# A change to a kernel

A Trainium2 kernel in raw Bass. Each change is traced through the code before it is run; then its result is given, and at the end why.

## The inputs

The reference program's inputs, by name, type and shape:

~~~text
x: float32 [6250, 64]
src: int32 [206250]
dst: int32 [206250]
edge_attr_16: float32 [206250, 16]
edge_attr_32: float32 [206250, 32]
L0_gnn_W1: float32 [80, 64]
L0_gnn_b1: float32 [64]
L0_gnn_Wres: float32 [64, 64]
L0_gnn_bres: float32 [64]
L1_gnn_Wq0: float32 [64, 64]
L1_gnn_bq0: float32 [64]
L1_gnn_Wk0: float32 [64, 64]
L1_gnn_bk0: float32 [64]
L1_gnn_Wv0: float32 [64, 64]
L1_gnn_bv0: float32 [64]
L1_gnn_We0: float32 [32, 64]
L1_gnn_Ws0: float32 [64, 64]
L1_gnn_bs0: float32 [64]
L1_gnn_Wq1: float32 [64, 64]
L1_gnn_bq1: float32 [64]
L1_gnn_Wk1: float32 [64, 64]
L1_gnn_bk1: float32 [64]
L1_gnn_Wv1: float32 [64, 64]
L1_gnn_bv1: float32 [64]
L1_gnn_We1: float32 [32, 64]
L1_gnn_Ws1: float32 [64, 64]
L1_gnn_bs1: float32 [64]
L1_gnn_Wq2: float32 [64, 64]
L1_gnn_bq2: float32 [64]
L1_gnn_Wk2: float32 [64, 64]
L1_gnn_bk2: float32 [64]
L1_gnn_Wv2: float32 [64, 64]
L1_gnn_bv2: float32 [64]
L1_gnn_We2: float32 [32, 64]
L1_gnn_Ws2: float32 [64, 64]
L1_gnn_bs2: float32 [64]
L1_gnn_prelu_a: float32 []
~~~

## The kernel

This version passes the check below. Parts that the changes do not touch are left out, as marked.

~~~python
import numpy as np
from contextlib import ExitStack
# ... lines 3 to 8 stand in the diff
ALU = mybir.AluOpType
ACT = mybir.ActivationFunctionType
AX = mybir.AxisListType
BIG = 2.0 ** 99
EPS = 1e-5
T = 8
BE = 128 * T
BIAS = 6
W = 42
SL = 4
LAST = T - 1
class Sizes:
    def __init__(self, n, e):
        self.n = n
        self.e = e
        self.blocks = -(-e // BE)
        self.blocks += self.blocks % 2
        self.tiles = -(-(n + 1 + W) // 256) * 2
        self.nc = self.tiles * 128
        self.idle = n + 1
# ... lines 29 to 45 left out
    def value(self):
        return self.i * 3 + self.c
def gnn_program(nc, z, a):
    ctx = ExitStack()
    with ctx:
        build(nc, z, a, ctx)
def build(nc, z, a, ctx):
    B, NCOL, NT, SM = z.blocks, z.nc, z.tiles, z.smax
    N = z.n
    QUADS = z.quads
    order_q = list(range(QUADS - 2)) + [QUADS - 1, QUADS - 2]
    PIECE = [QUADS // 3, QUADS // 3, QUADS - 2 * (QUADS // 3)]
    FROM = [0, PIECE[0], PIECE[0] + PIECE[1]]
    KG = -(-SM // 4)
    def sb(name, shape, dt=F32):
        return ctx.enter_context(nc.sbuf_tensor(name, shape, dt))
    def pb(name, shape, dt=F32):
        return ctx.enter_context(nc.psum_tensor(name, shape, dt))
    def sem(name):
        return ctx.enter_context(nc.semaphore(name))
# ... lines 66 to 72 stand in the diff
    bd16 = sb("bd16", [128, T * 64])
    wn = sb("wn", [128, 4, 256])
    bd32 = sb("bd32", [128, 3, 256])
    pra = sb("pra", [128, 1])
    dn = sb("dn", [128, 2, 4, 2])
    ident = sb("ident", [128, 128])
    cmat = sb("cmat", [128, W])
    cmb = sb("cmb", [128, W], BF16)
    idb = sb("idb", [128, 128], BF16)
    e0 = sb("e0", [64, 1])
    f0 = sb("f0", [128, 1])
    bf = sb("bf", [128, SM])
    pmi = sb("pmi", [128, 1], I32)
    pmf = sb("pmf", [128, 5])
    bfp = sb("bfp", [128, SM])
    tbl = sb("tbl", [128, SM, 2], I32)
    ntr = sb("ntr", [128, 1], I32)
    pcol = sb("pcol", [128, 2, 2])
    ones = sb("ones", [128, 128])
    stg = sb("stg", [128, SL, 4, 64])
    stq = sb("stq", [128, SL, 4, 192], BF16)
    rq = sb("rq", [128, 2, 4, 64])
    spare_cols = [0]
    def scratch(parts, a, b, dt=F32):
        c0 = spare_cols[0]
        spare_cols[0] += a * b
        v = KVS[0:parts, :, :].rearrange("p t c -> p (t c)")[:, c0:c0 + a * b]
        v = v if dt is F32 else v.bitcast(dt)
        return v.rearrange("p (a b) -> p a b", a=a)
    fl, flf = scratch(1, 2, B, I32), scratch(1, 2, B)
    wi, wf = scratch(1, 2, B, I32), scratch(1, 4, B)
    pe_, n3 = scratch(1, 4, B + 1), scratch(1, 2, SM)
    cmp_, dlh = scratch(128, 2, SM), scratch(128, 2, 128)
    ioi, iof = scratch(128, 1, SM, I32)[:, 0, :], scratch(128, 1, SM)[:, 0, :]
    Gall = sb("Gall", [128, 3 * T * 128])
    G = [Gall[:, 128 * T * u:128 * T * u + 128 * T].rearrange("p (j c) -> p j c", c=128) for u in range(3)]
    dwide = Gall[:, 0:B * T].bitcast(I32)
# ... lines 110 to 116 stand in the diff
    ioW = sb("ioW", [128, W])
    ioq = sb("ioq", [128, 4], I32)
    sdn = [sb(f"sdn{u}", [128, 3 * T], I32) for u in range(3)]
    ea = [sb(f"ea{u}", [128, 256]) for u in range(3)]
    dr = [sb(f"dr{u}", [16, 128], I32) for u in range(3)]
    qw = [sb(f"qw{u}", [128, 64], BF16) for u in range(3)]
    O = [sb(f"O{u}", [128, T, W]) for u in range(3)]
    Ob = [sb(f"Ob{u}", [128, T, W], BF16) for u in range(3)]
    db = [sb(f"db{u}", [128, T * 128], I16) for u in range(3)]
    OTs = [sb(f"OTs{u}", [128, T, 128], BF16) for u in range(3)]
    kj = sb("kj", [128, T, 64])
    vj = [sb(f"vj{u}", [128, T, 64]) for u in range(3)]
    vals = [sb(f"vals{u}", [128, T, 66]) for u in range(3)]
    al = [sb(f"al{u}", [128, 2 * T]) for u in range(3)]
    tb = [sb(f"tb{u}", [16, 128]) for u in range(3)]
    flg = [sb(f"flg{u}", [16, 128]) for u in range(3)]
    Fs = sb("Fs", [16, 128])
    fw = [sb(f"fw{u}", [128, T, 8], BF16) for u in range(3)]
    cont = [sb(f"cont{u}", [128, 1]) for u in range(3)]
    cr = sb("cr", [128, 8], BF16)
# ... lines 137 to 156 left out
    pG = pb("pG", [128, 512])
# ... lines 158 to 164 left out
    pPick = pG[:, :].rearrange("p (i c) -> p i c", i=4)
    pSumY = pY[:, 256:256 + W]
    pFac = pG[0:66, 64:65]
    pFacS = pS[0:66, 200:201]
    pFacY = pY[0:66, 200:201]
    def dram(name, shape, dt=F32):
        return nc.dram_tensor(name, shape, dt, kind="Internal").ap()
    PT = dram("PT", [NCOL, 192], BF16)
    D16 = dram("D16", [B, BE], I16)
    K16 = dram("K16", [4 * KG, 128], I16)
    KV = [dram(f"KV{l}", [NCOL, 128]) for l in range(3)]
    QT = [dram(f"QT{l}", [NCOL, 192], BF16) for l in range(3)]
    def place(names):
        return {n: k + 1 for k, n in enumerate(names)}
# ... lines 179 to 188 left out
    su_V, su_P, su_G, su_A = sem("setup_V"), sem("setup_P"), sem("setup_G"), sem("setup_A")
# ... lines 190 to 192 left out
    pSV = place(["bd16", "bd32", "cmb", "idb", "iof", "flf", "span", "spanf", "guess", "guessf", "rest",
                 "under", "over1", "zero", "one", "windows", "fix", "windows1", "scan", "delta", "step", "step0", "pcol", "f0", "cmp0", "dlh0", "cmp1", "dlh1",
                 "base", "base1", "over", "base2", "tbase", "tblock", "n0", "n1", "n2", "ntr", "me0", "onb",
                 "cb", "cbh0", "cbh1", "rowf", "rowf4", "row1", "row2", "row12", "rowin", "thirds", "below", "third", "rowbase", "narrow", "iop", "quads", "quads1", "quads2", "prow", "srcT", "ioW", "ioq"] + [f"qz{u}" for u in range(3)]
                + [f"flg{u}" for u in range(3)] + [f"one{u}" for u in range(3)])
    pSP = place(["t0", "d0", "t1", "d1", "f0", "s0", "s1", "g0", "g1"])
    pSG = place(["ident0", "cmat0", "e00", "ones", "wn0", "ident", "cmat", "e0", "row", "iota"])
    idle = float(z.idle)
    def sync_setup(e):
        e.dma_start(dwide, a["dr"].rearrange("b j p -> (b j p)").rearrange("(p c) -> p c", p=128)).then_inc(s_dw, 16)
        e.dma_start(XR[:, :, :], a["x"].rearrange("(t p) c -> p t c", p=128)).then_inc(s_x, 16)
        e.wait_ge(su_V, pSV["bd32"])
        e.wait_ge(su_G, pSG["wn0"])
        e.dma_start(wn[0:64, 0, 128:192], a["W1"][0:64, :]).then_inc(s_w, 16)
        e.dma_start(wn[64:65, 0, 128:192], row(a["b1"], 1)).then_inc(s_w, 16)
        e.dma_start(wn[0:64, 0, 192:256], a["Wres"]).then_inc(s_w, 16)
        e.dma_start(wn[64:65, 0, 192:256], row(a["bres"], 1)).then_inc(s_w, 16)
        for j in range(T):
            e.dma_start(bd16[16 * j:16 * j + 16, 64 * j:64 * j + 64], a["W1"][64:80, :]).then_inc(s_w, 16)
        for l in range(3):
            for m, c in enumerate("kvqs"):
                e.dma_start(wn[0:64, l + 1, 64 * m:64 * m + 64], a[f"W{c}{l}"]).then_inc(s_w, 16)
                e.dma_start(wn[64:65, l + 1, 64 * m:64 * m + 64], row(a[f"b{c}{l}"], 1)).then_inc(s_w, 16)
            for j in range(4):
                e.dma_start(bd32[32 * j:32 * j + 32, l, 64 * j:64 * j + 64], a[f"We{l}"]).then_inc(s_w, 16)
        e.wait_ge(su_V, pSV["narrow"])
        e.dma_start(D16.rearrange("b m -> (b m)").rearrange("(p c) -> p c", p=128), dnarrow).then_inc(s_dn, 16)
        e.dma_start(pra[:, :], a["prelu"].rearrange("(a m) -> a m", a=1).to_broadcast([128, 1])).then_inc(s_w, 16)
# ... lines 221 to 228 stand in the diff
        e.memset(cmat[:, :], 0.0).then_inc(su_G, 1)
        e.memset(e0[:, :], 0.0).then_inc(su_G, 1)
        e.memset(ones[:, :], 1.0).then_inc(su_G, 1)
        e.memset(wn[:, :, :], 0.0).then_inc(su_G, 1)
        e.wait_ge(su_G, pSG["ones"])
        e.affine_select(out=ident[:, :], in_=ident[:, :], compare_op=ALU.not_equal, fill=1.0,
                        base=0, pattern=[[-1, 128]], channel_multiplier=1).then_inc(su_G, 1)
        e.affine_select(out=cmat[:, :], in_=cmat[:, :], compare_op=ALU.not_equal, fill=1.0,
                        base=-127, pattern=[[128, W]], channel_multiplier=1).then_inc(su_G, 1)
        e.affine_select(out=e0[:, :], in_=e0[:, :], compare_op=ALU.not_equal, fill=1.0,
                        base=0, pattern=[[1, 1]], channel_multiplier=1).then_inc(su_G, 1)
        e.iota(pmi[:, :], pattern=[[0, 1]], base=0, channel_multiplier=1).then_inc(su_G, 1)
        e.iota(ioi[:, :], pattern=[[1, SM]], base=0, channel_multiplier=0).then_inc(su_G, 1)
    def vector_setup(e):
        e.memset(bd16[:, :], 0.0).then_inc(su_V, 1)
        e.memset(bd32[:, :, :], 0.0).then_inc(su_V, 1)
        e.wait_ge(su_G, pSG["iota"])
        e.tensor_copy(cmb[:, :], cmat[:, :]).then_inc(su_V, 1)
        e.tensor_copy(idb[:, :], ident[:, :]).then_inc(su_V, 1)
# ... lines 248 to 250 left out
        e.tensor_tensor(wi[:, 0, :], fl[:, 1, :], fl[:, 0, :], ALU.subtract).then_inc(su_V, 1)
# ... lines 252 to 266 left out
        e.wait_ge(su_V, pSV["one"])
        e.tensor_tensor(pe_[:, 0, 0:B], wf[:, 1, :], wf[:, 3, :], ALU.add).then_inc(su_V, 1)
        e.wait_ge(su_V, pSV["windows"])
        e.tensor_tensor(pe_[:, 0, 0:B], pe_[:, 0, 0:B], wf[:, 2, :], ALU.subtract).then_inc(su_V, 1)
# ... lines 271 to 279 left out
        e.tensor_tensor(pe_[:, 0, 0:B - 1], pe_[:, 2, 1:B], pe_[:, 2, 0:B - 1], ALU.subtract).then_inc(su_V, 1)
# ... lines 281 to 286 left out
        for k in range(2):
            e.tensor_scalar(cmp_[0:HB, k, :], iof[0:HB, :], pcol[0:HB, 0, k:k + 1], None,
                            ALU.is_ge).then_inc(su_V, 1)
            e.tensor_scalar(dlh[0:HB, k, :], ones[0:HB, :], pcol[0:HB, 1, k:k + 1], None,
# ... lines 291 to 293 left out
        e.scalar_tensor_tensor(bf[:, :], iof[:, :], float(W), pG[:, 0:SM], ALU.mult, ALU.add).then_inc(su_V, 1)
# ... lines 295 to 335 left out
        for k, q in enumerate(order_q):
# ... lines 337 to 349 left out
    def tensor_setup(e):
        e.wait_ge(su_V, pSV["step0"])
        e.wait_ge(su_G, pSG["iota"])
        for k in range(2):
            e.matmul(pQ[0:HB, k:k + 1], pe_[:, 1, 1 + k:B + 1:2], ones[0:1, 0:1],
                     start=True, stop=True).then_inc(su_P, 1)
            e.matmul(pQ[0:HB, 2 + k:3 + k], pe_[:, 0, k:B:2], ones[0:1, 0:1],
                     start=True, stop=True).then_inc(su_P, 1)
        e.matmul(pQ[:, 4:5], ones[0:1, :], flf[:, 0, 0:1], start=True, stop=True).then_inc(su_P, 1)
        e.wait_ge(su_V, pSV["dlh1"])
        for k in range(2):
            e.matmul(pS[:, 0:SM], ones[0:HB, :], cmp_[0:HB, k, :],
                     start=k == 0, stop=k == 1).then_inc(su_P, 1)
        for k in range(2):
            e.matmul(pG[:, 0:SM], dlh[0:HB, k, :], cmp_[0:HB, k, :],
# ... lines 365 to 373 left out
    def tensor_keys(e):
        for g in range(4):
            p = e.transpose(pG[0:KG, 128 * g:128 * g + 128], srcT[:, KG * g:KG * g + KG], ident[:, :])
        p.then_inc(key_P, 1)
    def vector_keys(e):
        e.wait_ge(key_P, 1)
        e.tensor_copy(key_i, pG[0:KG, :]).then_inc(key_V, 1)
        e.wait_ge(key_V, 1)
        e.tensor_scalar(key_hi, key_i, 9, 7, ALU.logical_shift_right, ALU.logical_shift_left).then_inc(key_V, 1)
        e.tensor_scalar(key_lo, key_i, 127, None, ALU.bitwise_and).then_inc(key_V, 1)
        e.wait_ge(key_V, 3)
        e.tensor_tensor(key_n, key_hi, key_lo, ALU.add).then_inc(key_V, 1)
    NG = -(-NT // 4)
    tiles_of = [min(4, NT - 4 * c) for c in range(NG)]
    PART = 4
    parts = [(c, min(c + PART, NG)) for c in range(0, NG, PART)]
    s_kv = [sem(f"kv_landed{k}") for k in range(SL)]
    s_qt = [sem(f"q_landed{k}") for k in range(SL)]
    kv_stored, qt_stored = [0] * SL, [0] * SL
    def node_phase(name, kind, w, H, kv, qt):
        own = {k: sem(f"{name}_{k}") for k in "VPAG"}
        norm = kind in ("first", "mean")
        folds = kind != "first"
        tables = kind != "last"
# ... lines 398 to 409 stand in the diff
                       range(*parts[n - 1]) if n else ()) for n in range(len(parts) + 1)]
        elif tables:
            rounds = [([c] if c < NG else [], [c - 1] if 1 <= c <= NG else [], [c - 2] if c >= 2 else [])
                      for c in range(NG + 2)]
        else:
            rounds = [(range(*p), (), ()) for p in parts]
        late = range(NG) if kv is not None else ()
        fold_V = ["den", "rcp", "avg", "val"] + {"mid": ["neg", "act"]}.get(kind, ["xr"])
        end_V = fold_V[-1]
        norm_V = ["sum", "mean", "cen", "sq", "ssq", "var", "rstd", "nrm"]
        col_bank = (pE[2], pY)
        kv_bank = (pE[0], pE[1])
        q_bank = (pQ, pE[0] if kv is None else pE[2])
        q_P, q_A, q_V = ["qs"], ["qf", "sk", "hi"], ["rr", "mi", "lo"]
# ... lines 424 to 430 stand in the diff
            if norm:
                for c in co:
                    oP += [("tr", c)]
                    oA += [("col", c)]
                if fo:
                    oV += [(o, n) for o in norm_V]
                    oA += [("std", n)]
            if tables and not norm:
                for c in co:
                    oP += [("tr", c)]
                    oA += [("col", c)]
            for c in ta:
                if kv is not None:
                    oP += [("mm", c)]
                    oA += [("ev", c)]
                else:
                    oP += [(o, c) for o in q_P]
                    oA += [(o, c) for o in q_A]
# ... lines 449 to 456 stand in the diff
        def cells(c):
            return slice(4 * c, 4 * c + tiles_of[c])
        def cover(c, j):
            return slice(512 * c + 128 * j, 512 * c + 128 * j + 128)
        def tensor(e, ready, between=None):
            for s, v in ready:
                e.wait_ge(s, v)
            for n, (fo, co, ta) in enumerate(rounds):
                if folds:
                    for c in fo:
                        fold_P(e, c)
                if tables:
                    for c in co:
                        columns_P(e, c)
                for c in ta:
                    if kv is not None:
                        rows_P(e, c)
                    else:
                        query_P(e, c)
            if between is not None:
                between(e)
            for c in late:
                query_P(e, c)
        def fold_P(e, c):
            ra = (pS, pG)[c % 2]
            if c >= 2:
                e.wait_ge(own["V"], pV["avg", c - 2])
            for j in range(tiles_of[c]):
                p = e.transpose(ra[:, rows * j:rows * j + rows], acc[0:rows, cover(c, j)], ident[0:rows, 0:rows])
            p.then_inc(own["P"], 1)
        def columns_P(e, c):
            if norm:
                e.wait_ge(own["V"], pV["nrm", round_of(c)])
            else:
                e.wait_ge(own["V"], pV[end_V, c])
            if c >= 2:
                e.wait_ge(own["A"], pA["col", c - 2])
            if norm:
                for j in range(tiles_of[c]):
                    p = e.transpose(col_bank[c % 2][0:64, 128 * j:128 * j + 128], WK[:, 4 * c + j, :], ident[:, :])
            else:
                for h in range(tiles_of[c] // 2):
                    two = WK[:, 4 * c + 2 * h:4 * c + 2 * h + 2, :].rearrange("p t c -> p (t c)")
                    p = e.transpose(col_bank[c % 2][:, 128 * h:128 * h + 128], two, ident[:, :])
# ... lines 501 to 506 stand in the diff
                p = e.matmul(kv_bank[c % 2][:, 128 * j:128 * j + 128], hT[:, cover(c, j)], wn[:, w, 0:128],
                             start=True, stop=True)
            p.then_inc(own["P"], 1)
        def query_P(e, c):
            e.wait_ge(own["A"], pA["col", c])
            if c >= 2:
                e.wait_ge(own["A"], pA["sk", c - 2])
            for j in range(tiles_of[c]):
                p = e.matmul(q_bank[c % 2][:, 128 * j:128 * j + 128], hT[:, cover(c, j)], wn[:, w, 128:256],
                             start=True, stop=True)
            p.then_inc(own["P"], 1)
        def scalar(e, ready):
            for s, v in ready:
                e.wait_ge(s, v)
            for n, (fo, co, ta) in enumerate(rounds):
                if norm:
                    for c in co:
                        columns_A(e, c)
                    if fo:
                        ts = slice(4 * fo[0], min(4 * fo[-1] + 4, NT))
                        e.wait_ge(own["V"], pV["var", n])
                        e.activation(st[:, 2, ts], st[:, 1, ts], ACT.Sqrt).then_inc(own["A"], 1)
                if tables and not norm:
                    for c in co:
                        columns_A(e, c)
                for c in ta:
                    if kv is not None:
                        rows_A(e, c)
                    else:
# ... lines 536 to 541 stand in the diff
                e.activation(hT[0:64, 512 * c:512 * c + 128 * tiles_of[c]],
                             col_bank[c % 2][0:64, 0:128 * tiles_of[c]], func).then_inc(own["A"], 1)
                return
            h2 = tiles_of[c] // 2
            cols = hT[0:64, 512 * c:512 * c + 256 * h2].rearrange("p (h k n) -> p h k n", h=h2, k=2)
            halves = [col_bank[c % 2][64 * k:64 * k + 64, 0:128 * h2].rearrange("p (h n) -> p h n", h=h2)
                      for k in range(2)]
            e.activation(cols[:, :, 0, :], halves[0], func)
            e.activation(cols[:, :, 1, :], halves[1], func).then_inc(own["A"], 1)
        def rows_A(e, c):
            m = tiles_of[c]
# ... lines 553 to 558 stand in the diff
            if c >= SL:
                e.wait_ge(own["V"], pV["lo", c - SL])
            e.wait_ge(own["P"], pP["qs", c])
            e.activation(stg[:, g, 0:m, :], both[:, :, 0:64], ACT.Copy).then_inc(own["A"], 1)
            e.activation(SQ[:, cells(c), :], both[:, :, 64:128], ACT.Copy).then_inc(own["A"], 1)
            if before_qt[c]:
                e.wait_ge(s_qt[g], before_qt[c])
            e.wait_ge(own["A"], pA["qf", c])
            e.activation(stq[:, g, 0:m, 0:64], stg[:, g, 0:m, :], ACT.Copy).then_inc(own["A"], 1)
        def sync(e, between=None):
            if kv is not None:
                for c in range(NG):
                    e.wait_ge(own["A"], pA["ev", c])
                    e.dma_start(kv[512 * c:512 * c + 128 * tiles_of[c], :].rearrange("(t p) c -> p t c", p=128),
                                KVS[:, cells(c), :]).then_inc(s_kv[c % SL], 16)
            if between is not None:
                between(e)
            for c in range(NG):
                e.wait_ge(own["V"], pV["lo", c])
                e.dma_start(qt[512 * c:512 * c + 128 * tiles_of[c], :].rearrange("(t p) c -> p t c", p=128),
                            stq[:, c % SL, 0:tiles_of[c], :]).then_inc(s_qt[c % SL], 16)
# ... lines 580 to 585 stand in the diff
                e.wait_ge(s, v)
            for n, (fo, co, ta) in enumerate(rounds):
                if folds:
                    for c in fo:
                        fold_V_ops(e, c)
                if norm and fo:
                    norm_V_ops(e, n, fo)
                if kv is None:
                    for c in ta:
                        query_V(e, c)
            if between is not None:
# ... lines 597 to 602 stand in the diff
            den = dn[:, u, 0:m, 0:H]
            val, skip, xr = WK[:, cells(c), :], SQ[:, cells(c), :], XR[:, cells(c), :]
            e.wait_ge(own["P"], pP["ftr", c])
            e.tensor_scalar(den, pr[:, :, 64:64 + H], 1.0 if kind == "mean" else 1e-16, None,
                            ALU.max if kind == "mean" else ALU.add).then_inc(own["V"], 1)
            e.wait_ge(own["V"], pV["den", c])
            e.reciprocal(den, den).then_inc(own["V"], 1)
            e.wait_ge(own["V"], pV["rcp", c])
            e.tensor_tensor(
                val.rearrange("p t (h c) -> p t h c", h=H), pr[:, :, 0:64].rearrange("p t (h c) -> p t h c", h=H),
                den.unsqueeze(3).to_broadcast([128, m, H, 64 // H]), ALU.mult).then_inc(own["V"], 1)
            e.wait_ge(own["V"], pV["avg", c])
            e.tensor_tensor(val, val, skip, ALU.add).then_inc(own["V"], 1)
            e.wait_ge(own["V"], pV["val", c])
            if kind == "mean":
                e.scalar_tensor_tensor(xr, val, 0.0, xr, ALU.max, ALU.add).then_inc(own["V"], 1)
            elif kind == "last":
                e.tensor_tensor(xr, xr, val, ALU.add).then_inc(own["V"], 1)
            else:
                e.tensor_scalar(skip, val, 0.0, pra[:, 0:1], ALU.min, ALU.mult).then_inc(own["V"], 1)
                e.wait_ge(own["V"], pV["neg", c])
                e.scalar_tensor_tensor(val, val, 0.0, skip, ALU.max, ALU.add).then_inc(own["V"], 1)
        def norm_V_ops(e, n, fo):
            ts = slice(4 * fo[0], min(4 * fo[-1] + 4, NT))
            wide = [st[:, k, ts].unsqueeze(2).to_broadcast([128, ts.stop - ts.start, 64]) for k in range(4)]
            if folds:
                e.wait_ge(own["V"], pV[end_V, fo[-1]])
            e.tensor_reduce(st[:, 0, ts], XR[:, ts, :], AX.X, ALU.add).then_inc(own["V"], 1)
            e.wait_ge(own["V"], pV["sum", n])
            e.tensor_scalar(st[:, 0, ts], st[:, 0, ts], 1.0 / 64, None, ALU.mult).then_inc(own["V"], 1)
            e.wait_ge(own["V"], pV["mean", n])
            e.tensor_tensor(WK[:, ts, :], XR[:, ts, :], wide[0], ALU.subtract).then_inc(own["V"], 1)
            e.wait_ge(own["V"], pV["cen", n])
            e.tensor_tensor(SQ[:, ts, :], WK[:, ts, :], WK[:, ts, :], ALU.mult).then_inc(own["V"], 1)
            e.wait_ge(own["V"], pV["sq", n])
            e.tensor_reduce(st[:, 1, ts], SQ[:, ts, :], AX.X, ALU.add).then_inc(own["V"], 1)
            e.wait_ge(own["V"], pV["ssq", n])
            e.tensor_scalar(st[:, 1, ts], st[:, 1, ts], 1.0 / 64, EPS, ALU.mult, ALU.add).then_inc(own["V"], 1)
            e.wait_ge(own["A"], pA["std", n])
            e.reciprocal(st[:, 3, ts], st[:, 2, ts]).then_inc(own["V"], 1)
            e.wait_ge(own["V"], pV["rstd", n])
            e.tensor_tensor(WK[:, ts, :], WK[:, ts, :], wide[3], ALU.mult).then_inc(own["V"], 1)
        def query_V(e, c):
            g, m4 = c % SL, tiles_of[c]
            hi, lo, mi = (stq[:, g, 0:m4, 64 * k:64 * k + 64] for k in range(3))
            rr = rq[:, c % 2, 0:m4, :]
            e.wait_ge(own["A"], pA["hi", c])
            e.tensor_tensor(rr, stg[:, g, 0:m4, :], hi, ALU.subtract).then_inc(own["V"], 1)
            e.wait_ge(own["V"], pV["rr", c])
# ... lines 652 to 657 stand in the diff
                    kv_tables=list(zip(s_kv, kv_stored)), q_tables=list(zip(s_qt, qt_stored)),
                    parts=[(own["V"], v) for v in part_end])
    spare = sem("spare")
    def edge_pass(name, kind, l, heads, qtab, kvtab, eat):
        H, C = heads, 64 // heads
        scale = 1.0 / float(np.sqrt(np.float32(C)))
        att = kind == "att"
        AR = 64 + H
        if att:
            order = {
                "V": ["A sel", "A kj", "A vj", "B fhi", "B fm", "B flo", "B cr", "Z OT", "A prod", "A alpha", "C d1", "C d",
                      "Z cont", "Z last", "A flag", "A O", "Z oh", "B X", "B Mhi", "B Mm", "B Mlo", "B df", "C vals",
                      "D facc", "D acc", "A scan"],
                "P": ["B Fb", "A q", "D agg7", "B Mn", "Z e", "A aT", "A gp", "B Me"],
                "A": ["A tb", "C w", "C wide", "A lb", "A Ob", "B fb", "B fbw"],
            }
        else:
            order = {
                "V": ["C acc", "Z src", "Z O", "Z OT"],
# ... lines 677 to 690 left out
        pos = {k: {o[2:]: n for n, o in enumerate(order[k])} for k in order}
# ... lines 692 to 697 left out
        sums = [pSumY, pSumY, pSumY] if att else [pG, pQ, pY]
# ... lines 699 to 726 left out
        def v_O(e, s):
# ... lines 728 to 730 left out
            return e.scalar_tensor_tensor(
                O[u][:, :, :], sdn[u][:, T:2 * T].unsqueeze(2).to_broadcast([128, T, W]),
                bf[:, bass.ds(s.value(), 1)],
                columns.unsqueeze(1).to_broadcast([128, T, W]), ALU.subtract, ALU.is_equal)
# ... lines 735 to 748 left out
        def v_cont(e, s):
            u, before = s.slot, (s - 1).slot
            if isinstance(s.i, int) and s.i == 0 and s.c == 0:
                return e.memset(cont[u][:, :], 0.0)
            return e.tensor_scalar(cont[u][:, :], sdn[before][:, 2 * T - 1:2 * T],
# ... lines 754 to 756 left out
        def v_sel(e, s, inc, n):
            u = s.slot
            to = G[u][:, LAST, :]
# ... lines 760 to 762 left out
            e.tensor_tensor(msk[:, :], ioq[:, :], quarter[:, :].to_broadcast([128, 4]),
# ... lines 764 to 773 left out
        def v_oh(e, s):
            k = (s.slot - pick_slot) % 3
            m, f = PIECE[k], FROM[k]
            if k == 0:
                e.wait_ge(s_k, s.times(16, 16 * (2 - first_pick // 3)))
            return e.scalar_tensor_tensor(
                oh[s.slot][:, 0:m, :], kb[:, :].unsqueeze(1).to_broadcast([128, m, 128]), prow[:, 0:1],
                pQd[:, f:f + m].unsqueeze(2).to_broadcast([128, m, 128]), ALU.subtract, ALU.is_equal)
        def v_kj(e, s):
# ... lines 783 to 789 left out
            return e.tensor_tensor(kj[:, :, :].rearrange("p (h x j) c -> p h x j c", h=2, x=2), G[u][:, :, 0:64].rearrange("p (h x j) c -> p h x j c", h=2, x=2), pEtiles[u], ALU.add)
        def v_vj(e, s):
            u = s.slot
            return e.tensor_tensor(vj[u][:, :, :].rearrange("p (h x j) c -> p h x j c", h=2, x=2), G[u][:, :, 64:128].rearrange("p (h x j) c -> p h x j c", h=2, x=2), pEtiles[u], ALU.add)
# ... lines 794 to 802 left out
        def v_flag(e, s):
            u = s.slot
            after(e, "A", "tb", s)
            return e.tensor_tensor(flg[u][0:H * T, 1:128], tb[u][0:H * T, 0:127], tb[u][0:H * T, 1:128],
                                   ALU.subtract)
# ... lines 808 to 813 left out
        def masked(e, s, out):
            return e.tensor_tensor(out, pFb[:, 0:H * T].rearrange("p (h j) -> p j h", h=H),
                                   lm[s.slot][:, :].unsqueeze(2).to_broadcast([128, T, H]), ALU.mult)
# ... lines 817 to 821 left out
        def v_flo(e, s):
            u = s.slot
            after(e, "V", "fm", s)
            return e.tensor_tensor(fw[u][:, :, H:2 * H], fm[:, :, 0:H], fw[u][:, :, 0:H], ALU.subtract)
# ... lines 826 to 838 left out
        def v_Mlo(e, s):
            after(e, "V", "Mm", s)
            return e.tensor_tensor(Mb[:, H:2 * H], Mm[:, 0:H], Mb[:, 0:H], ALU.subtract)
        def v_df(e, s):
            return e.tensor_tensor(df[:, 0:H], X[:, 0:H, T], Mm[:, 0:H], ALU.subtract)
        def v_d1(e, s):
            u = s.slot
            return e.tensor_tensor(d1[:, :, 0:H], al[u][:, 0:H * T].rearrange("p (h j) -> p j h", h=H),
                                   pme[:, :, 0:H], ALU.subtract)
        def v_d(e, s):
            after(e, "V", "d1", s)
            return e.tensor_tensor(dd[:, :, 0:H], d1[:, :, 0:H], pme[:, :, H:2 * H], ALU.subtract)
        def weights(s):
            return pE[(s + 1).slot][:, 0:H * T].rearrange("p (j h) -> p j h", h=H)
        def v_vals(e, s):
            u = s.slot
            after(e, "A", "wide", s)
            return e.tensor_tensor(
                vals[u][:, :, 0:64].rearrange("p j (h c) -> p j h c", h=H),
                vj[u][:, :, :].rearrange("p j (h c) -> p j h c", h=H),
                weights(s).unsqueeze(3).to_broadcast([128, T, H, C]), ALU.mult)
        clipped = "the setup clips every entry of the table to this range"
# ... lines 861 to 930 left out
        def p_aT(e, s):
# ... lines 932 to 934 left out
            return e.transpose(pAT[0:H * T, :], al[u][:, 0:H * T], ident[:, :])
        def p_Fb(e, s):
            after(e, "V", "scan", s)
            hold(e)
            return e.transpose(pFb[:, 0:H * T], Fs[0:H * T, :], ident[0:H * T, 0:H * T])
# ... lines 940 to 953 left out
            u = s.slot
            if j == 0:
                after(e, "V", "Mlo", s)
                hold(e)
            return e.matmul(pme[:, j, :], OTs[u][0:W, j, :], Mb[:, 0:3 * H],
                            start=True, stop=True)
        def p_agg(e, s, j, out=None):
            u = s.slot
            if j == 0 and not att:
                after(e, "A", "relu", s)
            out = sums[u] if out is None else out
            return e.matmul(out[0:AR, 0:W], vals[u][:, j, 0:AR], O[u][:, j, :], start=j == 0, stop=j == T - 1)
        def p_gp(e, s):
            k = (s.slot - pick_slot) % 3
            after(e, "V", "oh", s)
            hold(e)
            if k == 0 and picks(s):
                after(e, "V", "sel", s)
                hold(e)
# ... lines 973 to 981 stand in the diff
        def a_tb(e, s):
            u = s.slot
            rows_for(e, s)
            return e.activation(tb[u][0:H * T, :], dr[u][0:H * T, :], ACT.Identity, scale=BIG)
        def a_lb(e, s):
            u = s.slot
            after(e, "V", "O", s)
            return e.activation(fw[u][:, :, 2 * H:3 * H], lm[u][:, :].unsqueeze(2).to_broadcast([128, T, H]),
                                ACT.Copy, scale=BIG)
        def a_Ob(e, s):
            u = s.slot
            return e.activation(Ob[u][:, :, :], O[u][:, :, :], ACT.Copy)
        def a_fb(e, s):
            after(e, "V", "df", s)
            return e.activation(
                fb[s.slot][:, 0:64].rearrange("p (h c) -> p h c", h=H),
                df[:, 0:H].unsqueeze(2).to_broadcast([W, H, C]), ACT.Exp, scale=scale)
        def a_fbw(e, s):
            return e.activation(fb[s.slot][:, 64:64 + H], df[:, 0:H], ACT.Exp, scale=scale)
# ... lines 1001 to 1019 left out
        bank = {3: pG, 2: pE[2], 1: pE[0], 0: pE[1]}
        fac_at = {k: bank[k][0:66, 64:65] for k in (3, 2, 1)}
        def vector_drain(e, n):
# ... lines 1023 to 1034 left out
            e.tensor_tensor(kj[:, 0:TT, :].rearrange("p (h x j) c -> p h x j c", h=HT, x=2),
                            G[s0.slot][:, 0:TT, 0:64].rearrange("p (h x j) c -> p h x j c", h=HT, x=2),
                            pEtiles[s0.slot][:, 0:HT], ALU.add).then_inc(dV, 1)
            e.tensor_tensor(vj[s0.slot][:, 0:TT, :].rearrange("p (h x j) c -> p h x j c", h=HT, x=2),
                            G[s0.slot][:, 0:TT, 64:128].rearrange("p (h x j) c -> p h x j c", h=HT, x=2),
# ... lines 1040 to 1110 left out
        def weigh_tail(e, s):
            u = s.slot
            return e.tensor_tensor(
                vals[u][:, 0:TT, 0:64].rearrange("p j (h c) -> p j h c", h=H),
                vj[u][:, 0:TT, :].rearrange("p j (h c) -> p j h c", h=H),
                vals[u][:, 0:TT, 64:64 + H].unsqueeze(3).to_broadcast([128, TT, H, C]), ALU.mult)
        def split_flo(e, s):
            u = s.slot
            return e.tensor_tensor(fw[u][:, :, H:2 * H], fm[:, :, 0:H], fw[u][:, :, 0:H], ALU.subtract)
        def minus(e):
            return e.tensor_tensor(dd[:, :, 0:H], d1[:, :, 0:H], pme[:, :, H:2 * H], ALU.subtract)
        def flags(e, s):
            u = s.slot
            return e.tensor_tensor(flg[u][0:H * T, 1:128], tb[u][0:H * T, 0:127], tb[u][0:H * T, 1:128],
                                   ALU.subtract)
        def one_hot(e, s):
            u = s.slot
            return e.scalar_tensor_tensor(
                O[u][:, :, :], sdn[u][:, T:2 * T].unsqueeze(2).to_broadcast([128, T, W]),
                bf[:, bass.ds(s.value(), 1)],
                ioW[:, :].unsqueeze(1).to_broadcast([128, T, W]), ALU.subtract, ALU.is_equal)
        def weigh(e, s):
            u = s.slot
            return e.tensor_tensor(
                vals[u][:, :, 0:64].rearrange("p j (h c) -> p j h c", h=H),
                vj[u][:, :, :].rearrange("p j (h c) -> p j h c", h=H),
                vals[u][:, :, 64:64 + H].unsqueeze(3).to_broadcast([128, T, H, C]), ALU.mult)
        def maxima(e, s, k):
# ... lines 1139 to 1143 left out
            e.tensor_tensor(Mb[:, H:2 * H], Mm[:, 0:H], Mb[:, 0:H], ALU.subtract).then_inc(dV, 1)
# ... lines 1145 to 1147 left out
        def tensor_drain(e, n):
# ... lines 1149 to 1152 left out
            e.transpose(pFb[:, 0:H * T], Fs[0:H * T, :], ident[0:H * T, 0:H * T]).then_inc(dP, 1)
# ... lines 1154 to 1170 left out
            e.transpose(pAT[0:H * T, :], al[s0.slot][:, 0:H * T], ident[:, :]).then_inc(dP, 1)
# ... lines 1172 to 1179 left out
            e.transpose(pFb[:, 0:H * T], Fs[0:H * T, :], ident[0:H * T, 0:H * T]).then_inc(dP, 1)
# ... lines 1181 to 1224 left out
        def scalar_drain(e, n):
# ... lines 1226 to 1229 left out
            e.activation(fw[s0.slot][:, :, 2 * H:3 * H], lm[s0.slot][:, :].unsqueeze(2).to_broadcast([128, T, H]),
                         ACT.Copy, scale=BIG).then_inc(dA, 1)
# ... lines 1232 to 1247 left out
        def factor(e, s):
            return e.activation(
                fb[s.slot][:, 0:64].rearrange("p (h c) -> p h c", h=H),
                df[:, 0:H].unsqueeze(2).to_broadcast([W, H, C]), ACT.Exp, scale=scale)
# ... lines 1252 to 1258 left out
        def vector_step(e, t, on):
# ... lines 1260 to 1315 left out
            else:
                missing(e, "V", t, "oh", "oh")
# ... lines 1318 to 1344 left out
        def tensor_step(e, t, on):
            pP = prog["P"]
            zt, at, bt, dt = t + 2, t + 1, t, t - 2
            if not att:
                if "A" in on:
                    p_e0(e, at).then_inc(pP, 1)
                else:
                    missing(e, "P", t, "e", "e")
                if "B" in on:
                    for j in range(T - 1):
                        p_agg(e, bt, j)
                    p_agg(e, bt, T - 1).then_inc(pP, 1)
                else:
                    missing(e, "P", t, "agg7", "agg7")
                if "A" in on:
                    for j in range(T - 1):
                        p_q(e, at, j)
                    p_q(e, at, T - 1).then_inc(pP, 1)
# ... lines 1363 to 1365 left out
            if "B" in on:
                p_Fb(e, bt).then_inc(pP, 1)
            else:
                missing(e, "P", t, "Fb", "Fb")
            if "A" in on:
                for j in range(T - 1):
                    p_q(e, at, j)
                p_q(e, at, T - 1).then_inc(pP, 1)
            else:
                missing(e, "P", t, "q", "q")
            if "D" in on:
# ... lines 1377 to 1381 left out
                p_agg(e, dt, T - 1).then_inc(pP, 1)
            else:
                missing(e, "P", t, "agg7", "agg7")
            if "B" in on:
# ... lines 1386 to 1388 left out
                p_Mn(e, bt, T).then_inc(pP, 1)
            else:
                missing(e, "P", t, "Mn", "Mn")
            if "Z" in on:
                p_e0(e, zt)
                p_e1(e, zt).then_inc(pP, 1)
            else:
                missing(e, "P", t, "e", "e")
            if "A" in on:
                p_aT(e, at).then_inc(pP, 1)
            else:
                missing(e, "P", t, "aT", "aT")
            if made(at):
                p_gp(e, at).then_inc(pP, 1)
            else:
                missing(e, "P", t, "gp", "gp")
            if "B" in on:
                for j in range(T - 1):
                    p_Me(e, bt, j)
                p_Me(e, bt, T - 1).then_inc(pP, 1)
            else:
                missing(e, "P", t, "Me", "Me")
        def scalar_step(e, t, on):
            pA = prog["A"]
            at, bt, ct = t + 1, t, t - 1
            if "A" in on:
                a_tb(e, at).then_inc(pA, 1)
            else:
                missing(e, "A", t, "tb", "tb")
            if "C" in on:
                after(e, "V", "d", ct)
                a_w(e, ct).then_inc(pA, 1)
                a_wide(e, ct).then_inc(pA, 1)
            else:
                missing(e, "A", t, "w", "wide")
            if "A" in on:
                a_lb(e, at).then_inc(pA, 1)
                a_Ob(e, at).then_inc(pA, 1)
            else:
                missing(e, "A", t, "lb", "Ob")
            if "B" in on:
                a_fb(e, bt).then_inc(pA, 1)
                a_fbw(e, bt).then_inc(pA, 1)
# ... lines 1432 to 1436 left out
            e.sem_inc(prog["A"], (BIAS - 2) * K["A"])
# ... lines 1438 to 1458 left out
        def vector(e, begin):
            for s, v in begin:
                e.wait_ge(s, v)
            e.sem_inc(prog["V"], (BIAS - 2) * K["V"])
# ... lines 1463 to 1475 left out
            for c, on in enumerate(DRAIN, 1 + z.peel):
# ... lines 1477 to 1479 left out
        def tensor(e, begin):
            for s, v in begin:
                e.wait_ge(s, v)
            e.sem_inc(prog["P"], (BIAS - 2) * K["P"])
# ... lines 1484 to 1496 left out
            for c, on in enumerate(DRAIN, 1 + z.peel):
# ... lines 1498 to 1500 left out
        def scalar(e, begin):
            for s, v in begin:
                e.wait_ge(s, v)
            e.sem_inc(prog["A"], (BIAS - 2) * K["A"])
# ... lines 1505 to 1517 left out
            for c, on in enumerate(DRAIN, 1 + z.peel):
# ... lines 1519 to 1539 left out
        def load_db(e, s, b):
# ... lines 1541 to 1544 left out
            e.dma_start(db[u][:, :], D16[bass.ds(b, 1), :].to_broadcast([128, T * 128])).then_inc(
# ... lines 1546 to 1551 left out
        def load_keys(e, s):
            if not (isinstance(s.i, int) and s.c == first_pick):
                after(e, "V", "oh", s - 4)
                hold(e)
            e.dma_start(kb[:, :], K16[bass.ds(s.value(), 1), :].to_broadcast([128, 128])).then_inc(s_k, 16)
# ... lines 1557 to 1600 left out
        def sync(e, ready):
# ... lines 1602 to 1614 left out
            if att:
                after(e, "V", "oh", At(n, 1 + z.peel))
                hold(e)
                e.dma_start(kb[:, :], K16[0:1, :].to_broadcast([128, 128])).then_inc(s_k, 16)
# ... lines 1619 to 1632 left out
        def gathers(e, s, tiles=T):
# ... lines 1634 to 1636 left out
            for j in range(min(tiles, T - 1) if picks(s) else tiles):
# ... lines 1638 to 1645 left out
                e.indirect_dma_start(G[u][:, j, :], None, kvtab,
# ... lines 1647 to 1659 left out
        return dict(V=vector, P=tensor, A=scalar if att else scalar_mean, S=sync, E=sync_edges, G=pool if att else pool_ids)
# ... lines 1661 to 1663 left out
    att_pass, att_end = [], []
    for l in range(3):
        H = 2 if l < 2 else 1
        att_pass.append(edge_pass(f"a{l}", "att", l, H, QT[l], KV[l], a["ea32"]))
        if l < 2:
            att_end.append(node_phase(f"end{l}", "mid", l + 2, H, KV[l + 1], QT[l + 1]))
        else:
            att_end.append(node_phase("end2", "last", 0, H, None, None))
    before = [mean_end, att_end[0], att_end[1]]
    tables_in = (su_V, pSV["ntr"])
    fold_V = sem("fold_ready_V")
    bfp_V = sem("att_rows_V")
    Mb_V = sem("Mb_ready_V")
# ... lines 1677 to 1680 left out
    def _(e):
# ... lines 1682 to 1685 left out
        for l in range(3):
            att_pass[l]["E"](e, [(fold_V, l + 1), (s_dn, 16)])
            before[l]["S"](e, sync_keys if l == 0 else None)
            att_pass[l]["S"](e, before[l]["q_tables"])
# ... lines 1690 to 1699 left out
    def _(e):
        pool_setup(e)
        mean_pass["G"](e, [tables_in], [(s_dn, 16)])
        mean_end["G"](e)
        for l in range(3):
            att_pass[l]["G"](e, [], before[l]["kv_tables"] + [tables_in])
            att_end[l]["G"](e)
    @block.scalar
    def _(e):
        scalar_setup(e)
        first["A"](e, [])
        mean_pass["A"](e, [tables_in, (s_dn, 16)])
        mean_end["A"](e, [])
        for l in range(3):
            att_pass[l]["A"](e, [(Mb_V, l + 1)])
            att_end[l]["A"](e, [])
    @block.vector
    def _(e):
        vector_setup(e)
        e.wait_ge(su_V, len(pSV))
        first["V"](e, [(s_x, 16)])
        mean_pass["V"](e, [(su_A, 2), first["done"]["V"]])
        e.tensor_scalar(bfp[:, :], bf[:, :], pmf[:, 0:1], None, ALU.add).then_inc(bfp_V, 1)
        e.memset(df[:, :], 0.0).then_inc(fold_V, 1)
# ... lines 1724 to 1730 stand in the diff
    def _(e):
        tensor_setup(e)
        first["P"](e, [(su_A, 1), (s_w, W_ALL)])
        mean_pass["P"](e, [(s_w, W_ALL), first["done"]["V"], first["done"]["A"], (su_V, len(pSV))])
        mean_end["P"](e, [(fold_V, 1)], tensor_keys)
        for l in range(3):
            att_pass[l]["P"](e, [(Mb_V, l + 1), before[l]["done"]["A"], before[l]["done"]["V"], (key_V, 4)])
            att_end[l]["P"](e, [(fold_V, l + 2)])
def layout(x, src, dst, edge_attr_16, edge_attr_32, z):
    ep = z.blocks * BE
    out = {}
    xp = np.zeros((z.nc, 64), np.float32)
    xp[:z.n] = x
    out["x"] = xp
    s = np.zeros(ep, np.int32)
    s[:z.e] = src
    d = np.full(ep, z.n, np.int32)
    d[:z.e] = dst
    s3 = s.reshape(z.blocks, T, 128)
# ... lines 1750 to 1775 left out
def kernel(**inputs):
# ... lines 1777 to 1781 left out
    a = {k: nc.dram_tensor(f"in_{k}", v.shape, mybir.dt.from_np(v.dtype), kind="ExternalInput").ap()
         for k, v in arrays.items()}
    a["out"] = nc.dram_tensor("out_0", (z.n, 64), F32, kind="ExternalOutput").ap()
# ... lines 1785 to 1787 left out
~~~

## The check

Each version is built for the chip and then run in the instruction-level simulator with its race detector on. The run must end, and the outputs must be finite and agree with the reference within bounds. A version can fail by a data race, a semaphore race, a deadlock, NaN or inf, wrong values, a read of memory that it has not written, or a refusal by the build. The simulator fills memory that was never written with NaN and refuses most reads of bytes that still belong to an earlier tile. The race detector takes semaphore waits and drains, with what follows from them, as order. Queue order serves between TensorE's matmuls and transposes, except in the row-tile case below; on another engine it does not order a compute instruction's write after an earlier compute instruction's read, whatever the distance. It also counts as data races, when nothing orders them, two engines on one PSUM bank and 32-partition quadrant, reads included; two matmuls from different row tiles of one tiling mode into one bank and quadrant; and two Pool instructions in which different Q7 cores both read or both write the same 16 partitions, the cores being counted from each operand's start partition. A wait on an engine's compute instruction covers its earlier compute instructions. Most reads of SBUF or PSUM bytes last written under another tensor's name are refused, padding included.

## Change 1, to the kernel above

~~~diff
--- before.py
+++ after.py
@@ -3,6 +3,7 @@
 import concourse.bass as bass
 from concourse import mybir
 F32 = mybir.dt.float32
+F32R = mybir.dt.float32r
 I32 = mybir.dt.int32
 I16 = mybir.dt.int16
 BF16 = mybir.dt.bfloat16
@@ -66,7 +67,9 @@
     XR = sb("XR", [128, NT, 64])
     WK = sb("WK", [128, NT, 64])
     KVS = sb("KVS", [128, NT, 128])
+    KVH = nc.alloc_sbuf_tensor_at("KVH", [128, NT, 128], F32R, offset=nc.sbuf_base - 512 * NT)
     hT = sb("hT", [128, NCOL])
+    KVL = nc.alloc_sbuf_tensor_at("KVL", [128, NT, 128], F32R, offset=nc.sbuf_base - 512 * NT)
     acc = sb("acc", [66, NCOL])
     SQ = sb("SQ", [128, NT, 64])
     st = sb("st", [128, 4, NT])
@@ -110,7 +113,7 @@
     dnarrow = Gall[:, B * T:B * T + B * T // 2].bitcast(I16)
     srcT = sb("srcT", [128, 4 * KG])
     kb = sb("kb", [128, 128], I16)
-    oh = [sb(f"oh{u}", [128, PIECE[2], 128]) for u in range(3)]
+    oh = [sb(f"oh{u}", [128, PIECE[2], 128], F32R) for u in range(3)]
     quarter = sb("quarter", [128, 1], I32)
     msk = sb("msk", [128, 4])
     prow = sb("prow", [128, 1])
@@ -221,8 +224,8 @@
     def scalar_setup(e):
         e.dma_start(fl[:, 0, :], a["dst_first"]).then_inc(s_fl, 16)
         e.dma_start(fl[:, 1, :], a["dst_last"]).then_inc(s_fl, 16)
-        e.wait_ge(su_G, pSG["ident"])
-        e.activation(hT[64:128, :], ident[64:128, 64:65].to_broadcast([64, NCOL]), ACT.Copy).then_inc(su_A, 1)
+        e.wait_ge(su_G, pSG["ones"])
+        e.activation(hT[64:128, :], ones[64:128, 0:1].to_broadcast([64, NCOL]), ACT.Copy).then_inc(su_A, 1)
         e.activation(acc[:, :], ones[0:66, 0:1].to_broadcast([66, NCOL]), ACT.Copy, scale=0.0).then_inc(su_A, 1)
     def pool_setup(e):
         e.memset(ident[:, :], 0.0).then_inc(su_G, 1)
@@ -398,12 +401,13 @@
         rows = 64 + H
         func = ACT.Relu if norm else ACT.Copy
         kv_landed, qt_landed = list(kv_stored), list(qt_stored)
-        before_qt = {}
+        before_qt, after_kv = {}, {}
         for c in range(NG if tables else 0):
             before_qt[c] = qt_landed[c % SL]
             qt_landed[c % SL] += 16
             if kv is not None:
                 kv_landed[c % SL] += 16
+                after_kv[c] = kv_landed[c % SL]
         kv_stored[:], qt_stored[:] = kv_landed, qt_landed
         if norm:
             rounds = [(range(*parts[n]) if n < len(parts) else (), range(*parts[n - 1]) if n else (),
@@ -424,7 +428,7 @@
         oV, oP, oA, oG = [], [], [], []
         for n, (fo, co, ta) in enumerate(rounds):
             if folds:
-                oG += [("clr", c) for c in fo]
+                oG += [(o, c) for c in fo for o in (("one", "clr") if kind == "mid" else ("clr",))]
                 for c in fo:
                     oP += [("ftr", c)]
                     oV += [(o, c) for o in fold_V]
@@ -449,8 +453,10 @@
                     oV += [(o, c) for o in q_V]
         for c in late:
             oP += [(o, c) for o in q_P]
-            oA += [(o, c) for o in q_A]
-            oV += [(o, c) for o in q_V]
+            oA += [(o, c) for o in q_A + ["th"]] + ([("kh", c - 1)] if c else [])
+            oV += [(o, c) for o in q_V + ["kl"]]
+        if late:
+            oA += [("kh", NG - 1)]
         pV, pP, pA, pG_ = place(oV), place(oP), place(oA), place(oG)
         def round_of(c):
             return next(n for n, r in enumerate(rounds) if c in r[0])
@@ -501,6 +507,8 @@
             p.then_inc(own["P"], 1)
         def rows_P(e, c):
             e.wait_ge(own["A"], pA["col", c])
+            if kind == "mid":
+                e.wait_ge(own["G"], pG_["one", c])
             if c >= 2:
                 e.wait_ge(own["A"], pA["ev", c - 2])
             for j in range(tiles_of[c]):
@@ -536,6 +544,11 @@
                         query_A(e, c)
             for c in late:
                 query_A(e, c)
+                upper_A(e, c)
+                if c:
+                    upper_in_place_A(e, c - 1)
+            if late:
+                upper_in_place_A(e, NG - 1)
         def columns_A(e, c):
             e.wait_ge(own["P"], pP["tr", c])
             if norm:
@@ -553,6 +566,16 @@
             e.wait_ge(own["P"], pP["mm", c])
             e.activation(KVS[:, cells(c), :], kv_bank[c % 2][:, 0:128 * m].rearrange("p (t c) -> p t c", t=m),
                          ACT.Copy).then_inc(own["A"], 1)
+        def part(c):
+            return oh[c % 2][:, 0:tiles_of[c], :]
+        def upper_A(e, c):
+            if c >= 2:
+                e.wait_ge(own["A"], pA["kh", c - 2])
+            e.activation(part(c), KVS[:, cells(c), :], ACT.Copy).then_inc(own["A"], 1)
+        def upper_in_place_A(e, c):
+            e.wait_ge(own["V"], pV["kl", c])
+            e.wait_ge(s_kv[c % SL], after_kv[c])
+            e.activation(KVH[:, cells(c), :], part(c).bitcast(F32), ACT.Copy).then_inc(own["A"], 1)
         def query_A(e, c):
             g, m = c % SL, tiles_of[c]
             both = q_bank[c % 2][:, 0:128 * m].rearrange("p (t c) -> p t c", t=m)
@@ -580,6 +603,8 @@
         def pool(e):
             for c in range(NG):
                 e.wait_ge(own["P"], pP["ftr", c])
+                if kind == "mid":
+                    e.memset(hT[64:128, 512 * c:512 * c + 128 * tiles_of[c]], 1.0).then_inc(own["G"], 1)
                 e.memset(acc[:, 512 * c:512 * c + 128 * tiles_of[c]], 0.0).then_inc(own["G"], 1)
         def vector(e, ready, between=None):
             for s, v in ready:
@@ -597,6 +622,7 @@
                 between(e)
             for c in late:
                 query_V(e, c)
+                lower_V(e, c)
         def fold_V_ops(e, c):
             m, u = tiles_of[c], c % 2
             pr = (pS, pG)[u][:, 0:rows * m].rearrange("p (t c) -> p t c", c=rows)
@@ -652,6 +678,11 @@
             e.tensor_copy(mi, rr).then_inc(own["V"], 1)
             e.wait_ge(own["V"], pV["mi", c])
             e.tensor_tensor(lo, rr, mi, ALU.subtract).then_inc(own["V"], 1)
+        def lower_V(e, c):
+            e.wait_ge(own["A"], pA["th", c])
+            e.wait_ge(own["P"], pP["qs", c])
+            e.tensor_tensor(KVL[:, cells(c), :], KVS[:, cells(c), :], part(c).bitcast(F32),
+                            ALU.subtract).then_inc(own["V"], 1)
         done = {k: (own[k], len(o)) for k, o in zip("VPAG", (oV, oP, oA, oG))}
         part_end = [pV[end_V, c1 - 1] if folds else 0 for c0, c1 in parts]
         return dict(V=vector, P=tensor, A=scalar, G=pool, S=sync, done=done,
@@ -973,9 +1004,10 @@
             for n in range(PIECE[k]):
                 q = order_q[FROM[k] + n]
                 m = min(4, NT - 4 * q)
-                p = e.matmul(pG[:, 0:128 * m], oh[s.slot][:, n, :],
-                             KVS[:, 4 * q:4 * q + m, :].rearrange("p t c -> p (t c)"),
-                             start=k == 0 and n == 0, stop=k == 2 and n == PIECE[k] - 1)
+                for h, table in enumerate((KVH, KVL)):
+                    p = e.matmul(pG[:, 0:128 * m], oh[s.slot][:, n, :],
+                                 table[:, 4 * q:4 * q + m, :].rearrange("p t c -> p (t c)"),
+                                 start=k == 0 and n == 0 and h == 0, stop=k == 2 and n == PIECE[k] - 1 and h == 1)
             return p
         def p_fac(e, s, fac=pFac):
             return e.matmul(fac[0:AR, :], fb[s.slot][:, 0:AR], e0[0:W, :], start=True, stop=True)
@@ -1724,7 +1756,7 @@
         mean_end["V"](e, [(fold_V, 1)], vector_keys)
         for l in range(3):
             e.memset(Mb[:, :], BIG).then_inc(Mb_V, 1)
-            att_pass[l]["V"](e, [before[l]["done"]["G"], before[l]["done"]["V"], (Mb_V, l + 1), (bfp_V, 1)])
+            att_pass[l]["V"](e, [before[l]["done"]["G"], before[l]["done"]["V"], before[l]["done"]["A"], (Mb_V, l + 1), (bfp_V, 1)])
             e.memset(df[:, :], 0.0).then_inc(fold_V, 1)
             att_end[l]["V"](e, [(fold_V, l + 2)])
     @block.tensor
~~~

### Trace

1. Hunks in order.
- `F32R` is defined.
- `KVH` and `KVL` are placed at `nc.sbuf_base - 512 * NT`, just after `KVS` and `hT`.
- `oh[0..2]` become F32R.
- `scalar_setup` fills `hT[64:128]` from `ones` and waits `pSG["ones"]`.
- `after_kv[c]` records a count on `s_kv[c % SL]`.
- `oG` gains "one" (mid); `oA` gains "th"/"kh"; `oV` gains "kl".
- `rows_P` waits "one" when mid.
- `scalar` calls `upper_A` and `upper_in_place_A` in the late loop.
- `part`, `upper_A` and `upper_in_place_A` are defined.
- `pool` memsets `hT[64:128]`.
- `vector` calls `lower_V`, which is defined.
- `p_gp` does two F32R matmuls per quad.
- The att passes' vector also waits `done["A"]`.

2. Aliases. `KVS` is [128, NT, 128] fp32, that is 512·NT bytes per partition, and `hT` is [128, 128·NT] fp32, also 512·NT. Subtracting 512·NT right after each allocation lands on its start, if the allocator adds no padding. So `KVH` lies over `KVS` and `KVL` over `hT`. Cells 4c to 4c+3 of `KVL` are columns 512c to 512c+511 of `hT`.

3. Are reads under the right name? `p_gp` reads `KVH`, written by "kh", and `KVL`, written by "kl", for every c. The next mid phase rewrites `hT[0:64]` in `columns_A` and `hT[64:128]` in Pool's "one" before `rows_P`, which waits both. `KVS` is rewritten by "ev" before "th", "kl" and the DMA read it. "last" builds no tables. The names hold.

4. Setup. `ones` is Pool's fourth increment and the new wait is 4, so the read is covered. All of rows 64..127 of `hT` are now 1.0, where only row 64 was. Rows 65..127 of `wn` are zero from `e.memset(wn[:, :, :], 0.0)`, and the printed DMAs write rows 0..64 only. The product is unchanged.

5. Counts. Emission on scalar for c = 0 is qf, sk, hi, th; for c = 1 it is qf, sk, hi, th, kh0; after the loop comes kh(NG-1). `oA` lists the same. Vector emits rr, mi, lo, kl, as in `oV`. Pool emits one then clr, as in `oG`. Is there a cycle? "kl" c needs th c and qs c; kh c-1 needs kl c-1; th c needs kh c-2, emitted one trip earlier. None appears.

6. Overwrites. `lower_V` c writes over `hT` columns that `rows_P(c)` and `query_P(c)` read; `e.wait_ge(own["P"], pP["qs", c])` covers both. Reuse of `oh[c % 2]` waits kh c-2, which itself waited kl c-2. Afterwards `v_oh` waits `done["A"]` and `done["V"]`. Pool's "one" waits ftr, later on PE than every `KVL` matmul. These are ordered.

7. F32R. `oh`, `KVH` and `KVL` are all written by instructions with F32R outputs, and both operands of each matmul are F32R. The residual is formed against the rounded part, so high plus low gives back nearly all of the fp32 value. The start flag is only on the first matmul (q = 0, 512 columns) and the stop on the last. `part(c)` needs `PIECE[2] >= 4`; the value of QUADS is in left-out lines and is not guessed.

8. The in-place write. "kh" overwrites bytes that the `kv` DMA reads as `KVS`. Its guard is `e.wait_ge(s_kv[c % SL], after_kv[c])`. The issuer is `sync`: for each c it waits `pA["ev", c]`, then starts the DMA with `.then_inc(s_kv[c % SL], 16)`. Does anything keep DMA 4 from starting before DMA 0 has landed?
- SL is 4, so DMAs 0, 4 and 8 share `s_kv[0]`.
- On scalar every "ev" comes before the late loop, and `rows_A` has no visible wait on `s_kv`.
- In mean_end, with counts from zero, `after_kv[0]` = 16 and `after_kv[4]` = 32. When kh0 waits for 16, the sync engine may already have issued DMA 4, and DMA 8 if NG exceeds 8.

9. Can those increments meet the wait for 16? The Trainium skill's DMA page states that two DMAs in flight on one semaphore let a wait for an earlier one pass on the later one's engine completions, and that completion is not FIFO per issuing engine. So 16 can be made of parts of DMA 0 and DMA 4. The contrast is `s_qt`: there `before_qt[c]` is waited before the slot is refilled, and the next store waits "lo", so one DMA per semaphore is in flight. Waits on `kv_tables` take final totals. The new wait takes an intermediate count. NG must exceed 4: if QUADS is the number of groups of four tiles, as `q` indexing suggests, the room that `part(c)` needs requires NG of at least 8. This is a semaphore race, with an unordered overwrite of `KVS` behind it.

10. Pool's neighbours in mid phases. `e.memset(hT[64:128, ...], 1.0)` is followed with no wait by `e.memset(acc[:, ...], 0.0)`, 66 partitions from 0. Counting cores from the start partition, the first has core 0 on partitions 64..79, and the second has core 4 on partitions 64 and 65. The GPSIMD page of the Trainium skill says that consecutive Pool instructions are no barrier between cores, and the check counts different cores writing the same 16 partitions as a data race. Next trip's `ftr` wait concerns PE and does not order these two. This is a second fault, first reached in end0.

11. Weighing. Two unordered places stand. The semaphore fault is in mean_end, before any mid phase, and follows from the program whatever the timing. The Pool fault comes later. The forecast is a failure by a semaphore race on `s_kv`, with a data race as the next likely report.

Verdict before the run: it fails with a semaphore race (chance of passing: 14 in 100).

### Result

The version failed with a semaphore race.

~~~text
SemaphoreRace: Activation (I-3588) waits for semaphore $113 kv_landed0 >= 16, which can be met by SP (I-399) (incremented it to 16) and also by SP (I-423) (incremented it to 64): on hardware the wait may pass after either.
~~~

## Trying a fix

Steps 8 and 9 found it: the wait for 16 on `kv_landed0`, in `upper_in_place_A`, can be met by SP I-399 or by I-423, whose 64 is the count's fourth increment. The wait needs the phase's final total. Step 10's unordered Pool memsets are mended too.

~~~diff
--- before.py
+++ after.py
@@ -402,5 +402,5 @@
         func = ACT.Relu if norm else ACT.Copy
         kv_landed, qt_landed = list(kv_stored), list(qt_stored)
-        before_qt, after_kv = {}, {}
+        before_qt = {}
         for c in range(NG if tables else 0):
             before_qt[c] = qt_landed[c % SL]
@@ -408,5 +408,4 @@
             if kv is not None:
                 kv_landed[c % SL] += 16
-                after_kv[c] = kv_landed[c % SL]
         kv_stored[:], qt_stored[:] = kv_landed, qt_landed
         if norm:
@@ -575,5 +574,5 @@
         def upper_in_place_A(e, c):
             e.wait_ge(own["V"], pV["kl", c])
-            e.wait_ge(s_kv[c % SL], after_kv[c])
+            e.wait_ge(s_kv[c % SL], kv_landed[c % SL])
             e.activation(KVH[:, cells(c), :], part(c).bitcast(F32), ACT.Copy).then_inc(own["A"], 1)
         def query_A(e, c):
@@ -605,5 +604,8 @@
                 e.wait_ge(own["P"], pP["ftr", c])
                 if kind == "mid":
+                    if c:
+                        e.wait_ge(own["G"], pG_["clr", c - 1])
                     e.memset(hT[64:128, 512 * c:512 * c + 128 * tiles_of[c]], 1.0).then_inc(own["G"], 1)
+                    e.wait_ge(own["G"], pG_["one", c])
                 e.memset(acc[:, 512 * c:512 * c + 128 * tiles_of[c]], 0.0).then_inc(own["G"], 1)
         def vector(e, ready, between=None):
~~~

The final total needs every store on that semaphore, and the next phase's stores follow later "ev" instructions, so no uncounted increment can race. Every "ev" precedes the late loop, so no cycle arises. The Pool waits order both memset directions without changing counts. What remains is an error in later phases that the first stop hid, such as the aliases or Pool work in left-out lines. A pass is likely. Chance of passing: 79 in 100.

The patched version passed the check.

The run confirms that the race on `kv_landed0` is gone and that no later fault stops the check; the patched version was not run on a chip. It cures the fault. Each "kh" now waits for every store of its phase on its semaphore, also for those of other groups. The final total is not the only remedy, since a store could instead wait for the one before it on that semaphore. The two Pool waits were not tested alone.

## Why change 1 failed

The deciding rule comes from the message and from the Trainium skill's DMA page: while two DMAs are in flight on one semaphore, a wait for an intermediate count can pass on completions of the later one. Before the change, the `kv_tables` waits took final totals, and nothing overwrote `KVS` in place while its stores ran.

Results on a chip could be wrong (not run): the wait could pass early, and "kh" could overwrite `KVS` bytes with rounded values while store 0 still reads them.

The trace in hindsight. Steps 8 and 9 decided it: four-slot sharing, no wait between stores, an intermediate count. The message adds one store to the three that step 8 names. The count starts at zero, because the wait for store 0 is for 16, so 64 needs a fourth increment: store 12 exists and NG is at least 13. That settles step 9's doubt about NG, which rested on a reading of the left-out QUADS; its bound of 8 holds. Step 7's room for `part(c)` rests on the same unseen value. Step 10's second fault, the two Pool memsets, was not reported in the failing run; the patched version orders them with waits on `pG_["one", c]` and `pG_["clr", c - 1]`.

To carry over. When a change adds a wait for at least a count on a DMA semaphore, look at every increment that the wait does not count. Each must be ordered after the wait, or after the increments that the wait counts.
